# A change to a kernel

A Trainium2 kernel in raw Bass. Each change is traced through the code before it is run; then its result is given, and at the end why.

## The inputs

The reference program's inputs, by name, type and shape:

~~~text
x: float32 [12500, 32]
src: int32 [400000]
dst: int32 [400000]
edge_attr_10: float32 [400000, 10]
edge_attr_3: float32 [400000, 3]
edge_attr_32: float32 [400000, 32]
edge_weight: float32 [400000]
L1_gnn_u: float32 [1, 4]
L1_gnn_m1_g1: float32 [64]
L1_gnn_m1_b1: float32 [64]
L1_gnn_m1_w1: float32 [64, 64]
L1_gnn_m1_c1: float32 [64]
L1_gnn_m1_g2: float32 [64]
L1_gnn_m1_b2: float32 [64]
L1_gnn_m1_w2: float32 [64, 64]
L1_gnn_m1_c2: float32 [64]
L1_gnn_m1_g3: float32 [64]
L1_gnn_m1_b3: float32 [64]
L1_gnn_m1_w3: float32 [64, 64]
L1_gnn_m1_c3: float32 [64]
L1_gnn_m2_g1: float32 [96]
L1_gnn_m2_b1: float32 [96]
L1_gnn_m2_w1: float32 [96, 96]
L1_gnn_m2_c1: float32 [96]
L1_gnn_m2_g2: float32 [96]
L1_gnn_m2_b2: float32 [96]
L1_gnn_m2_w2: float32 [96, 96]
L1_gnn_m2_c2: float32 [96]
L1_gnn_m2_g3: float32 [96]
L1_gnn_m2_b3: float32 [96]
L1_gnn_m2_w3: float32 [96, 32]
L1_gnn_m2_c3: float32 [32]
L2_gnn_w: float32 [4, 32, 32]
L2_gnn_fc_w: float32 [1, 64]
L2_gnn_fc_b: float32 [1]
L2_gnn_bias: float32 [32]
L3_gnn_fc1_w1: float32 [10, 16]
L3_gnn_fc1_w2: float32 [16, 512]
L3_gnn_fc2_w1: float32 [10, 16]
L3_gnn_fc2_w2: float32 [16, 384]
~~~

## The kernel

This version passes the check below. Parts that the changes do not touch are left out, as marked.

~~~python
from contextlib import ExitStack
import numpy as np
import concourse.bass as bass
from concourse import mybir
P = 128
T = 5
SLOTS = 5
N, E, F = 12500, 400000, 32
NB = -(-N // P)
NP = NB * P
GROUPS = E // (P * T)
ITERS = GROUPS // SLOTS
# ... lines 13 to 21 left out
AX = mybir.AxisListType
EPS = 1e-5
SPAN = 16
STRIPS = 3
VT = 294
VR = VT * P
SCAN = VT // STRIPS
LONG = STRIPS * P
assert VR >= NP + E // SPAN and SCAN * STRIPS == VT and SCAN <= P
ONE, FULL = 1, 16
# ... lines 32 to 41 left out
def rep(ap, axis, n):
    a = ap.unsqueeze(axis)
    shape = list(a.shape)
    shape[axis] = n
    return a.broadcast_to(shape)
# ... lines 47 to 78 left out
def half_window_of(nc, eng, m, s, g):
    eng.sem_inc(s["windows"], 1)
# ... lines 81 to 87 left out
    before = further + GROUPS - 1
    dve.wait_ge(s[last], ONE + before + n)
def split_visits_dve(nc, dve, m, s, g, acc, width):
    first, n, further = half_window_of(nc, dve, m, s, g)
    before = further + g
    def add(k, at):
        dve.wait_ge(s["summed"], ONE + before + k + 1)
        dve.wait_ge(s["gained"], ONE + before + k)
        nc.vector.tensor_reduce(m["joined"][:, :], m["ps"][7][:, 0:PIECES * width].rearrange("p (k w) -> p w k", k=PIECES), AX.X, ALU.add
                                ).then_inc(s["added"], 1)
        dve.wait_ge(s["added"], ONE + before + k + 1)
        block = acc[:, bass.ds(at * width, width)]
        nc.vector.tensor_tensor(block, block, m["joined"][:, :], ALU.add).then_inc(s["gained"], 1)
# ... lines 101 to 106 left out
    before = further + g
# ... lines 108 to 141 left out
def stage_windows(nc, m, s):
    with nc.Block() as block:
        @block.vector
        def _(dve):
# ... lines 146 to 155 left out
            dve.wait_ge(s["turned"], ONE + 1)
# ... lines 157 to 190 left out
        def _(pe):
# ... lines 192 to 196 left out
            mm.then_inc(s["turned"], 1)
# ... lines 198 to 212 left out
def turn_keys_pe(nc, m, s, cols):
    for k in range(full_rows(cols)[1]):
# ... lines 215 to 219 left out
        mm.then_inc(s["turned"], 1)
def turn_keys_act(nc, act, m, s, cols):
    whole_tiles, banks = full_rows(cols)
    for k in range(banks):
        act.wait_ge(s["turned"], ONE + k + 1)
# ... lines 225 to 231 left out
        ins.then_inc(s["copied"], 1)
def turn_keys_sp(sp, m, s, cols, to):
    whole_tiles, banks = full_rows(cols)
    sp.wait_ge(s["copied"], ONE + banks)
# ... lines 236 to 272 left out
def stage_setup(nc, m, s):
    with nc.Block() as block:
        @block.sync
        def _(sp):
            sp.dma_start(m["src_int"][:, :], m["src"]).then_inc(s["loaded"], 16)
# ... lines 278 to 300 left out
        def _(dve):
# ... lines 302 to 307 left out
            nc.vector.tensor_scalar(m["before"][:, :], m["ramp"][:, :], m["part"][:, :], None, ALU.is_gt)
# ... lines 309 to 315 left out
            with dve.Fori(0, ITERS) as i:
                for j in range(SLOTS):
# ... lines 318 to 321 left out
                    nc.vector.tensor_tensor(cut(m["hot_high"][j][:, :], t=T), rep(m["high"][:, cols], 2, NB),
                                            rep(m["ramp"][:, 0:NB], 1, T), ALU.is_equal).then_inc(s["hot"], 1)
# ... lines 324 to 330 left out
        def _(pe):
# ... lines 332 to 337 left out
            with pe.Fori(0, ITERS) as i:
                for j in range(SLOTS):
                    pe.wait_ge(s["hot"], ONE + SLOTS * i + j + 1)
                    pe.sem_inc(s["going"], 1)
# ... lines 342 to 357 left out
class Ranks:
# ... lines 359 to 361 left out
    def at(self, i, n):
        return self.per * i + n
# ... lines 364 to 384 left out
    def turn_pe(self, pe, i, n):
# ... lines 386 to 389 left out
        pe.sem_inc(s["going"], 1)
# ... lines 391 to 402 left out
    def look_pe(self, pe, i, n):
# ... lines 404 to 408 left out
        pe.sem_inc(s["going"], 1)
# ... lines 410 to 424 left out
    def place_dve(self, dve, i, n):
        nc, m, s = self.nc, self.m, self.s
        dve.wait_ge(s["rank_picked"], ONE + self.at(i, n) + 1)
        with nc.allow_low_precision(reason="one term of each sum is a whole number below 2 ** 24, the others are zero"):
            nc.vector.tensor_reduce(m["places"][:, self.cols(i, n)], cut(m["picked"][:, :], t=T), AX.X, ALU.add).then_inc(s["rank_placed"], 1)
RANK_SEMS = "rank_hot rank_split rank_low rank_turned rank_looked rank_picked rank_placed"
def stage_convolve(nc, m, s):
    W = F + 1
    x = m["x"][:, :].rearrange("p (b f) -> p b f", f=F)
    ranks = Ranks(nc, m, s, 0, 5, lambda n: m["ps"][RAMP_BANK][:, 0:n])
    def hidden_pe(pe, i, j):
        pe.wait_ge(s["emb_in"][j], 16 * QUARTERS * (i + 1))
        pe.wait_ge(s["bent"], ONE + SLOTS * i + j)
        pe.sem_inc(s["going"], 1)
# ... lines 439 to 449 left out
    with nc.Block() as block:
# ... lines 451 to 515 left out
        def _(pe):
# ... lines 517 to 519 left out
            with pe.Fori(0, ITERS) as i:
                for j in range(SLOTS):
# ... lines 522 to 526 left out
                    pe.wait_ge(s["gathered"][j], 16 * T * (i + 1))
# ... lines 528 to 530 left out
        def _(sp):
# ... lines 532 to 537 left out
            def load(i, j):
                g = SLOTS * i + j
                sp.wait_ge(s["used"][j], ONE + i)
                sp.dma_start(m["index"][j][:, :], m["src"][:, bass.ds(g * T, T)]).then_inc(s["indexed"][j], 16)
# ... lines 542 to 546 left out
            def store(i, j):
# ... lines 548 to 551 left out
                sp.sem_inc(s["going_sp"], 1)
# ... lines 553 to 572 left out
        def _(pool):
            pool.wait_ge(s["stored"], 16)
            with pool.Fori(0, ITERS) as i:
                for j in range(SLOTS):
                    pool.wait_ge(s["indexed"][j], 16 * (i + 1))
                    pool.wait_ge(s["used"][j], ONE + i)
                    pool.sem_inc(s["going"], 1)
                    for t in range(T):
                        nc.gpsimd.indirect_dma_start(
                            out=m["rows"][j][:, t * SPLIT:(t + 1) * SPLIT], out_offset=None, in_=m["split_table"],
                            in_offset=bass.IndirectOffsetOnAxis(ap=m["index"][j][:, t:t + 1], axis=0),
                        ).then_inc(s["gathered"][j], 16)
# ... lines 585 to 638 left out
def stage_edges_first(nc, m, s):
# ... lines 640 to 643 left out
    with nc.Block() as block:
        @block.sync
        def _(sp):
            sp.dma_start(m["x_table"].rearrange("(b p) f -> p b f", p=P), x).then_inc(s["stored"], 16)
            for k, name in enumerate(("m1_w1", "m1_c1", "m1_g1", "m1_b1")):
                sp.dma_start(m["sb_" + name][:, :], m[name]).then_inc(s["weights"], 16)
            def load(i, j):
                g = SLOTS * i + j
                sp.wait_ge(s["turned"][j], ONE + i)
                sp.dma_start(m["index"][j][:, :], m["src"][:, bass.ds(g * T, T)]).then_inc(s["indexed"][j], 16)
# ... lines 654 to 666 left out
        def _(pool):
            pool.wait_ge(s["stored"], 16)
            with pool.Fori(0, ITERS) as i:
                for j in range(SLOTS):
                    pool.wait_ge(s["indexed"][j], 16 * (i + 1))
                    pool.wait_ge(s["turned"][j], ONE + i)
                    pool.sem_inc(s["going"], 1)
                    for t in range(T):
                        nc.gpsimd.indirect_dma_start(
                            out=m["rows"][j][:, t * C2:t * C2 + F], out_offset=None, in_=m["x_table"],
                            in_offset=bass.IndirectOffsetOnAxis(ap=m["index"][j][:, t:t + 1], axis=0),
                        ).then_inc(s["gathered"][j], 16)
        @block.vector
        def _(dve):
# ... lines 681 to 700 left out
            def flip(i, j):
                k = j % 2
                dve.wait_ge(s["turned"][j], ONE + i + 1)
                dve.wait_ge(s["multiplied"], ONE + (SLOTS * i + max(j - 1, 0)))
# ... lines 705 to 726 left out
        def _(act):
            roots_act(nc, act, s, 1, m["bn"][0:C2, 1:2])
            act.wait_ge(s["biased"], ONE + 1)
            with act.Fori(0, ITERS) as i:
                for j in range(SLOTS):
                    g = SLOTS * i + j
                    act.wait_ge(s["multiplied"], ONE + g + 1)
# ... lines 734 to 742 left out
        def _(pe):
# ... lines 744 to 753 left out
            def turn(i, j):
                pe.wait_ge(s["gathered"][j], 16 * T * (i + 1))
                pe.wait_ge(s["attr_in"][j], 16 * (i + 1))
                pe.wait_ge(s["flipped"], ONE + SLOTS * i + j)
                pe.sem_inc(s["going"], 1)
# ... lines 759 to 761 left out
                mm.then_inc(s["turned"][j], 1)
            def multiply(i, j):
# ... lines 764 to 766 left out
                pe.sem_inc(s["going"], 1)
                flipped = m["flipped"][j % 2]
                nc.tensor.matmul(m["ps"][4][0:H, :], m["w"][0:C2, 0:H], flipped[:, 0:512], start=True, stop=True)
                nc.tensor.matmul(m["ps"][5][0:H, 0:P], m["w"][0:C2, 0:H], flipped[:, 512:],
                                 start=True, stop=True).then_inc(s["multiplied"], 1)
# ... lines 772 to 800 left out
def stage_edges_second(nc, m, s):
    W = H + 1
# ... lines 803 to 805 left out
    there = lambda i, j, ahead: not isinstance(i, int) or 0 <= SLOTS * i + j + ahead < GROUPS
    at = lambda i, j, ahead: (i + (j + ahead) // SLOTS, (j + ahead) % SLOTS)
# ... lines 808 to 818 left out
    def products_pe(pe, i, j):
# ... lines 820 to 823 left out
        pe.sem_inc(s["going"], 1)
# ... lines 825 to 974 left out
def stage_nodes(nc, m, s):
    W = H + 1
    SW = SLAB * P
    with nc.Block() as block:
# ... lines 979 to 989 left out
        def _(act):
            roots_act(nc, act, s, 1, m["bn3"][0:H, 1:2])
            with act.Fori(0, SLABS) as i:
                act.wait_ge(s["turned"], ONE + i)
# ... lines 994 to 1017 left out
        def _(dve):
# ... lines 1019 to 1033 left out
            with dve.Fori(0, SLABS) as i:
                dve.wait_ge(s["turned"], ONE + i + 1)
# ... lines 1036 to 1087 left out
        def _(pe):
# ... lines 1089 to 1093 left out
            with pe.Fori(0, SLABS) as i:
                pe.wait_ge(s["slab"], ONE + i + 1)
                pe.wait_ge(s["flipped"], ONE + i)
                pe.sem_inc(s["going"], 1)
# ... lines 1098 to 1101 left out
                mm.then_inc(s["turned"], 1)
                pe.wait_ge(s["flipped"], ONE + i + 1)
                pe.wait_ge(s["agg_out"], ONE + i)
                pe.sem_inc(s["going"], 1)
# ... lines 1106 to 1108 left out
            for layer in range(3):
# ... lines 1110 to 1118 left out
                with pe.Fori(0, NCHUNKS) as c:
                    cols = bass.ds(c * CHUNK, CHUNK)
                    pe.wait_ge(s["lifted"], ONE + layer * NCHUNKS + c)
                    pe.sem_inc(s["going"], 1)
# ... lines 1123 to 1129 left out
            with pe.Fori(0, SLABS) as i:
                pe.wait_ge(s["slab"], ONE + SLABS + i + 1)
                pe.wait_ge(s["added"], ONE + i)
                pe.sem_inc(s["going"], 1)
# ... lines 1134 to 1137 left out
def stage_attention_tables(nc, m, s):
    with nc.Block() as block:
# ... lines 1140 to 1159 left out
        def _(pe):
# ... lines 1161 to 1166 left out
            with pe.Fori(0, SLABS) as i:
                pe.wait_ge(s["slab"], ONE + i + 1)
                pe.wait_ge(s["flipped"], ONE + i)
                pe.sem_inc(s["going"], 1)
# ... lines 1171 to 1173 left out
                mm.then_inc(s["turned"], 1)
                pe.wait_ge(s["flipped"], ONE + i + 1)
                pe.wait_ge(s["logits_out"], ONE + i)
                pe.sem_inc(s["going"], 1)
# ... lines 1178 to 1192 left out
        def _(act):
            with act.Fori(0, SLABS) as i:
                act.wait_ge(s["turned"], ONE + i)
                nc.scalar.copy(m["x_slab"][:, :], m["x"][:, bass.ds(i * SLAB * F, SLAB * F)]).then_inc(s["slab"], 1)
                act.wait_ge(s["turned"], ONE + i + 1)
# ... lines 1198 to 1201 left out
        def _(dve):
# ... lines 1203 to 1246 left out
            turned = m["ps"][4][:, 0:STRIPS * SCAN].rearrange("p (c q) -> p q c", q=SCAN)
            by_strip = lambda a: a[:, :].rearrange("p (q c) -> p q c", c=STRIPS)
            link(nc.vector.tensor_copy(by_strip(m["row_keys"]), turned))
# ... lines 1250 to 1260 left out
def stage_attention_scatter(nc, m, s):
# ... lines 1262 to 1266 left out
    def turned_further_dve(dve, i, j):
        _, n, further = half_window_of(nc, dve, m, s, SLOTS * i + j)
        dve.wait_ge(s["key_in"][j], 16 * (i + 1))
        with dve.If(n > 1):
# ... lines 1271 to 1275 left out
            dve.sem_inc(s["going_dve"], 1)
    def rows_dve(dve, i, j):
# ... lines 1278 to 1281 left out
        for k, (first, last) in enumerate(OF_BANK):
            whole = banks(j, k)[:, 0:(last - first) * OWN].rearrange("p (t k c) -> p t c k", k=PIECES, c=XA)
            ins = nc.vector.tensor_reduce(rows[:, first:last, :], whole, AX.X, ALU.add)
        ins.then_inc(s["joined"], 1)
    def own_pe(pe, i, j):
# ... lines 1287 to 1289 left out
        if not (isinstance(i, int) and g < 2):
            pe.wait_ge(s["joined"], ONE + g - 1)
        pe.sem_inc(s["going"], 1)
# ... lines 1293 to 1296 left out
        with pe.If(n > 1), pe.Fori(1, n) as k:
            w = nc.s_assert_within(first + k, 0, HALF_WINDOWS - 1, skip_runtime_bounds_check_because="visits end in the last window")
            pe.wait_ge(s["more_turned"], ONE + further + k)
            pe.sem_inc(s["going"], 1)
# ... lines 1301 to 1304 left out
    with nc.Block() as block:
        @block.sync
        def _(sp):
            def load(i, j):
                g = SLOTS * i + j
                if not (isinstance(i, int) and g < 3):
                    sp.wait_ge(s["joined"], ONE + g - 1)
                sp.sem_inc(s["going_sp"], 1)
# ... lines 1313 to 1339 left out
        def _(pool):
            with pool.Fori(0, ITERS) as i:
                for j in range(SLOTS):
                    pool.wait_ge(s["joined"], ONE + SLOTS * i + j + 1)
                    pool.wait_ge(s["place_now"][j], ONE + i + 1)
                    pool.sem_inc(s["going_pool"], 1)
                    for t in range(T):
                        nc.gpsimd.indirect_dma_start(
                            out=m["rows_dram"], out_offset=bass.IndirectOffsetOnAxis(ap=m["place_now"][j][:, t:t + 1], axis=0),
                            in_=m["rows"][j][:, t * XA:(t + 1) * XA], in_offset=None,
# ... lines 1350 to 1358 left out
def stage_attention_weigh(nc, m, s):
# ... lines 1360 to 1366 left out
    def weigh(eng, j, first, last):
        v, first, last = first // SPAN, first % SPAN, (last - 1) % SPAN + 1
        return eng.tensor_tensor(m["weighed"][j][:, v * SPAN * HF:(v + 1) * SPAN * HF].rearrange("p (h f e) -> p e h f", h=HEADS, f=F)[:, first:last],
                                 rep(of_tiles(j)[:, v, first:last, 0:F], 2, HEADS), rep(logits(j)[:, v, first:last], 3, F), ALU.mult)
    def tops_dve(dve, i, j):
        n = VSLOTS * i + j
        dve.wait_ge(s["row_in"][j], 16 * (i + 1))
        nc.vector.tensor_reduce(of_heads(m["most"][j][:, :]), of_tiles(j)[:, :, :, F:XA].rearrange("p v e h -> p v h e"), AX.X, ALU.max
                                ).then_inc(s["most"], 1)
        dve.wait_ge(s["own_in"][j], 16 * VG * (i + 1))
        for v in range(VG):
            ins = nc.vector.tensor_tensor(logits(j)[:, v], of_tiles(j)[:, v, :, F:XA], rep(m["own"][j][:, v * HEADS:(v + 1) * HEADS], 1, SPAN), ALU.add)
# ... lines 1379 to 1388 left out
        for v in range(VG):
            ins = nc.vector.tensor_tensor(logits(j)[:, v], logits(j)[:, v], rep(m["tops"][:, bass.ds(n * VH + v * HEADS, HEADS)], 1, SPAN), ALU.subtract)
        ins.then_inc(s["shifted"], 1)
    def sums_dve(dve, i, j):
# ... lines 1393 to 1395 left out
        nc.vector.tensor_reduce(of_heads(now("totals", n)), logits(j).rearrange("p v e h -> p v h e"), AX.X, ALU.add).then_inc(s["totalled"], 1)
# ... lines 1397 to 1399 left out
        nc.vector.tensor_reduce(m["vec"][j][:, :].rearrange("p (v w) -> p v w", v=VG),
                                m["weighed"][j][:, :].rearrange("p (v w e) -> p v w e", v=VG, w=HF), AX.X, ALU.add).then_inc(s["summed"], 1)
    with nc.Block() as block:
# ... lines 1403 to 1411 left out
        def _(pool):
            def owns(i, j):
                pool.wait_ge(s["source_now"][j], ONE + i + 1)
                pool.wait_ge(s["rows_free"][j], ONE + i)
                pool.sem_inc(s["going_pool"], 1)
                for v in range(VG):
                    nc.gpsimd.indirect_dma_start(
                        out=m["own"][j][:, v * HEADS:(v + 1) * HEADS], out_offset=None, in_=m["own_dram"],
                        in_offset=bass.IndirectOffsetOnAxis(ap=m["source_now"][j][:, v:v + 1], axis=0),
                    ).then_inc(s["own_in"][j], 16)
            def part(i, j):
# ... lines 1423 to 1426 left out
            with pool.Fori(0, VITERS - 1) as i:
                for j in range(VSLOTS):
                    part(i, j)
# ... lines 1430 to 1432 left out
            for j in range(VSLOTS):
                part(VITERS - 1, j)
# ... lines 1435 to 1477 left out
def stage_attention_tops(nc, m, s):
# ... lines 1479 to 1481 left out
    def widen(link, most, keys, before, after, same, length):
        d = 1
        while d < length:
            link(nc.vector.tensor_tensor(same[:, d:length], keys[:, d:length], keys[:, 0:length - d], ALU.not_equal))
            link(nc.vector.tensor_scalar(same[:, d:length], same[:, d:length], -BIG, None, ALU.mult))
            apart = rep(same[:, d:length], 1, HEADS) if len(most.shape) == 3 else same[:, d:length]
# ... lines 1488 to 1493 left out
    with nc.Block() as block:
        @block.vector
        def _(dve):
            link = Chain(dve, s["step"])
            dve.wait_ge(s["turned"], ONE + 1)
# ... lines 1499 to 1529 left out
        def _(pe):
# ... lines 1531 to 1533 left out
            mm.then_inc(s["turned"], 1)
# ... lines 1535 to 1553 left out
def stage_attention_unite(nc, m, s):
    W = HF + HEADS
# ... lines 1556 to 1558 left out
    def scale_dve(dve, i, j):
# ... lines 1560 to 1565 left out
        for v in range(VG):
            nc.vector.tensor_scalar(m["hot"][j][:, v * 2 * P:(v + 1) * 2 * P], m["ramp_two"][:, :], m["row_keys"][:, bass.ds(n * VG + v, 1)], None, ALU.is_equal)
            nc.vector.tensor_tensor(rows[:, v, 0:HF].rearrange("p (h f) -> p h f", f=F),
                                    m["vec"][j][:, v * HF:(v + 1) * HF].rearrange("p (h f) -> p h f", f=F), rep(factors[:, v], 2, F), ALU.mult)
        nc.vector.tensor_tensor(rows[:, :, HF:W], now("totals", n).rearrange("p (v h) -> p v h", h=HEADS), factors, ALU.mult
                                ).then_inc(s["scaled"], 1)
    def add_dve(dve, i, j):
        n = VSLOTS * i + j
        dve.wait_ge(s["summed"], ONE + n + 1)
        for v in range(VG):
            dve.sem_inc(s["windows"], 1)
            word = dve.value_load(m["first_row"][0:1, bass.ds(n * VG + v, 1)], min_val=0, max_val=NB - 1)
            b = nc.s_assert_within(word, 0, NB - 1, skip_runtime_bounds_check_because="a block's number")
            blocks = m["acc"][:, bass.ds(b * W, 2 * W)]
            dve.wait_ge(s["added"], ONE + n * VG + v)
            nc.vector.tensor_tensor(blocks, blocks, sums(j, v), ALU.add).then_inc(s["added"], 1)
    def products_pe(pe, i, j):
# ... lines 1583 to 1586 left out
        pe.sem_inc(s["going"], 1)
# ... lines 1588 to 1592 left out
    with nc.Block() as block:
        @block.sync
        def _(sp):
# ... lines 1596 to 1601 left out
            with sp.Fori(1, VITERS) as i:
                for j in range(VSLOTS):
                    sp.wait_ge(s["scaled"], ONE + VSLOTS * (i - 1) + j + 1)
                    sp.sem_inc(s["going_sp"], 1)
# ... lines 1606 to 1610 left out
        def _(dve):
# ... lines 1612 to 1628 left out
            with dve.Fori(0, SLABS) as i:
                dve.wait_ge(s["turned"], ONE + i)
                sums = m["acc"][:, bass.ds(i * SLAB * W, SLAB * W)].rearrange("p (b w) -> p b w", w=W)
                for h in range(HEADS):
                    ins = nc.vector.tensor_tensor(
                        m["slab"][:, :].rearrange("p (b f) -> p b f", b=SLAB)[:, :, h * F:(h + 1) * F],
                        sums[:, :, h * F:(h + 1) * F],
                        rep(m["total"][:, bass.ds(i * SLAB * HEADS, SLAB * HEADS)].rearrange("p (b h) -> p b h", h=HEADS)[:, :, h], 2, F),
# ... lines 1637 to 1643 left out
            link(nc.vector.tensor_tensor(cubed(m["x"]), cubed(m["x"]), rep(m["sb_bias"][:, :], 1, NB), ALU.add))
            layer_norm(nc, dve, link, s, 1, cubed(m["x"]), cubed(m["tmp"]), m["mean"][:, :], m["root"][:, :])
        @block.scalar
        def _(act):
            with act.Fori(0, SLABS) as i:
                act.wait_ge(s["turned"], ONE + i + 1)
# ... lines 1650 to 1654 left out
        def _(pe):
# ... lines 1656 to 1662 left out
            with pe.Fori(0, SLABS) as i:
                pe.wait_ge(s["slab"], ONE + i + 1)
                pe.wait_ge(s["flipped"], ONE + i)
                pe.sem_inc(s["going"], 1)
                for b in range(SLAB):
                    mm = nc.tensor.transpose(m["ps"][b // 4][:, b % 4 * P:(b % 4 + 1) * P], m["slab"][:, b * P:(b + 1) * P], m["ident"][:, :])
                mm.then_inc(s["turned"], 1)
                pe.wait_ge(s["flipped"], ONE + i + 1)
                pe.wait_ge(s["result_out"], ONE + i)
                pe.sem_inc(s["going"], 1)
# ... lines 1673 to 1676 left out
U8, K16 = 8, 16
EMB = 10
SCALE1 = 1.0 / (EMB ** 0.5 * K16 ** 0.5 * (4 * U8) ** 0.5)
SCALE2 = 1.0 / (EMB ** 0.5 * K16 ** 0.5 * (2 * U8) ** 0.5)
# ... lines 1681 to 1696 left out
def stage_directions(nc, m, s):
    with nc.Block() as block:
        @block.sync
        def _(sp):
# ... lines 1701 to 1710 left out
            for dotted in range(2):
                for u in range(U8):
                    rows = m["w_second"][K16 * u:K16 * (u + 1), 4 * U8 * dotted:4 * U8 * (dotted + 1)]
                    for k in range(2):
                        part = m["conv_w2"][:, (1 - k) * P:(2 - k) * P].rearrange("k (o e n) -> k o e n", e=2, n=U8)[:, :, dotted, u]
                        sp.dma_start(rows[:, k * U8:(k + 1) * U8], part, allow_slow_non_contiguous=True).then_inc(s["weights"], 16)
                    part = m["conv_w2"][:, 256 + 64 * dotted:320 + 64 * dotted].rearrange("k (o n) -> k o n", n=U8)[:, :, u]
                    sp.dma_start(rows[:, 2 * U8:3 * U8], part, allow_slow_non_contiguous=True).then_inc(s["weights"], 16)
# ... lines 1719 to 1721 left out
            sp.dma_start(m["x_table"].rearrange("(b p) f -> p b f", p=P), m["tmp"][:, :].rearrange("p (b f) -> p b f", f=F)).then_inc(s["stored"], 16)
# ... lines 1723 to 1726 left out
        def _(dve):
# ... lines 1728 to 1737 left out
            link(nc.vector.tensor_scalar(m["part_at"][:, :], m["starts"][:, :], m["part"][:, :], None, ALU.add))
# ... lines 1739 to 1750 left out
            link(nc.vector.tensor_reduce(m["length"][:, :], m["squared"][:, 0:COLS * 3].rearrange("p (c k) -> p c k", k=3), AX.X, ALU.add))
            reciprocal_root(nc, dve, link, s, 1, m["length"][:, :])
            link(nc.vector.tensor_tensor(dirs, dirs, rep(m["length"][:, :], 2, 3), ALU.mult))
# ... lines 1754 to 1760 left out
            link(nc.vector.tensor_copy(m["unit_int"][:, P:P + 1], m["part"][:, :]))
# ... lines 1762 to 1766 left out
            link(nc.vector.tensor_copy(place, m["part"][:, :]))
# ... lines 1768 to 1774 left out
def stage_tensor_product(nc, m, s):
    W = F
    CHUNKS = 4
    blocks = lambda: m["u"][:, :].rearrange("p (t b w) -> p t b w", t=T, b=4)
    axes = lambda j: m["axes"][j][:, :].rearrange("p (t c) -> p t c", c=3)
# ... lines 1780 to 1789 left out
    def at(i, j, off):
        return i + (j + off) // SLOTS, (j + off) % SLOTS
    def there(i, j, off):
        return not isinstance(i, int) or 0 <= SLOTS * i + j + off < GROUPS
    def hot(g, k):
        return nc.vector.scalar_tensor_tensor(cut(m["onehot_more"][:, :], t=T), rep(m["keys"][:, bass.ds(T * g, T)], 2, P),
                                              m["starts"][:, bass.ds(k, 1)], rep(m["ramp"][:, :], 1, T), ALU.subtract, ALU.is_equal)
    def words_of(eng, g):
        eng.sem_inc(s["windows"], 1)
        word = eng.value_load(m["window"][32:33, bass.ds(g, 1)], min_val=0, max_val=2 ** 30)
        block = lambda v: nc.s_assert_within(v, 0, HALF_WINDOWS - 1, skip_runtime_bounds_check_because="a half window's number")
        visits = lambda v: nc.s_assert_within(v, 0, NB, skip_runtime_bounds_check_because="a group's visits")
        return block(word & 255), visits((word >> 15) & 127), block(word >> 22), visits((word >> 8) & 127)
    def turn_words(eng, i, j):
        g = SLOTS * i + j
        if isinstance(i, int) and not 0 <= g < GROUPS:
            first, n, _ = half_window_of(nc, eng, m, s, g + 2 if g < 0 else g - 3)
            return first, n, first, n
        return words_of(eng, g)
    def sp_group(sp, i, j, again):
        g = SLOTS * i + j
        if again:
            sp.wait_ge(s["copied"][j], ONE + i)
        sp.dma_start(m["index"][j][:, :], m["src"][:, bass.ds(g * T, T)]).then_inc(s["indexed"][j], 16)
        if again or j >= 3:
            sp.wait_ge(s["owned"], ONE + g - 1)
        sp.dma_start(m["hot_turned"][j % 3][:, :], m["turned_dram"][bass.ds(g, 1)].rearrange("g p e -> (g p) e")).then_inc(s["turned_in"][j], 16)
        if again:
            sp.wait_ge(s["gated"], ONE + g - SLOTS + 1)
        sp.dma_start(m["key_row"][j % 3][:, :], key_row_of(m, g, "dst_rows")).then_inc(s["key_in"][j], 16)
        sp.dma_start(m["axes"][j][:, :], m["dirs_dram"][:, bass.ds(g * 3 * T, 3 * T)]).then_inc(s["axes_in"][j], 16)
        sp.dma_start(m["strength"][j][:, :], m["edge_weight"][:, bass.ds(g * T, T)]).then_inc(s["axes_in"][j], 16)
        if again:
            sp.wait_ge(s["doubled"], ONE + CHUNKS * (g - SLOTS + 1))
        for k, name in enumerate(("h1", "h2")):
            sp.dma_start(m[name][j][:, :],
                         m["hidden_dram"][bass.ds(g, 1), K16 * k:K16 * (k + 1), :].rearrange("g h e -> (g h) e").unsqueeze(0).broadcast_to([U8, K16, T * P])
                         ).then_inc(s["hidden_in"][j], 16)
        if again:
# ... lines 1829 to 1834 stand in the diff
        rows = m["rows_x"][j][:, :].rearrange("p (t b w) -> p t b w", t=T, b=4)
        nc.scalar.copy(blocks()[:, :, :, K16:K16 + U8], rows).then_inc(s["copied"][j], 1)
    def act_hot(act, i, j):
        g = SLOTS * i + j
        act.wait_ge(s["hot_in"][j], 16 * (i + 1))
        if not (isinstance(i, int) and g < 2):
            act.wait_ge(s["first_summed"], ONE + g - 1)
        nc.scalar.copy(m["onehot"][j % 3][:, :], m["hot_half"][j][:, :]).then_inc(s["hot_whole"], 1)
    def act_flip(act, i, j, half):
        act.wait_ge(s["turned"], ONE + 2 * (SLOTS * i + j) + half + 1)
# ... lines 1845 to 1854 left out
    def act_turn(act, i, j):
# ... lines 1856 to 1864 left out
            act_tanh(act, *at(i, j, -2))
        if there(i, j, 1):
            act_flip(act, *at(i, j, 1), 1)
        if there(i, j, 0):
            act_units(act, i, j, 1)
        if there(i, j, -1):
# ... lines 1871 to 1890 stand in the diff
            dve.wait_ge(s["hidden_in"][j], 32 * (i + 1))
        for pair in range(2):
            dve.wait_ge(s["brackets"], ONE + CHUNKS * (SLOTS * i + j) + 2 * half + pair + 1)
            nc.vector.tensor_tensor(m["first"][2 * half + pair][:, :].rearrange("p (k e) -> p k e", k=2), bank_pair(4 + 2 * pair, width),
                                    rep(m["h1"][j][:, columns(half)], 1, 2), ALU.mult).then_inc(s["weighted"], 1)
    def dve_second(dve, i, j, half):
        width = HALVES[half][1]
        for pair in range(2):
            dve.wait_ge(s["spread"], ONE + CHUNKS * (SLOTS * i + j) + 2 * half + pair + 1)
            nc.vector.tensor_tensor(m["second"][pair][:, :].rearrange("p (k e) -> p k e", k=2)[:, :, columns(half)],
                                    bank_pair(4 + 2 * pair, width), rep(m["h2"][j][:, columns(half)], 1, 2),
                                    ALU.mult).then_inc(s["doubled"], 1)
    def dve_totals(dve, i, j):
        g = SLOTS * i + j
        r, out = axes(j), returned()
# ... lines 1906 to 1909 left out
        dve.wait_ge(s["prepared"], ONE + (min(g + 4, GROUPS) if isinstance(i, int) else g + 4))
        nc.vector.tensor_tensor(along, out[:, :, 1:4, 0:K16], rep(r, 3, K16), ALU.mult).then_inc(s["along"], 1)
        nc.vector.tensor_tensor(vectors, rep(out[:, :, 0, K16:K16 + U8], 2, 3), rep(r, 3, U8), ALU.mult).then_inc(s["vector_parts"], 1)
        dve.wait_ge(s["along"], ONE + g + 1)
        nc.vector.tensor_reduce(summed, along.rearrange("p t c w -> p t w c"), AX.X, ALU.add).then_inc(s["totalled"], 1)
        dve.wait_ge(s["vector_parts"], ONE + g + 1)
        nc.vector.tensor_tensor(vectors, vectors, out[:, :, 1:4, K16:K16 + U8], ALU.add).then_inc(s["vectored"], 1)
        dve.wait_ge(s["totalled"], ONE + g + 1)
        nc.vector.tensor_tensor(cut(m["unbounded"][:, :], t=T), summed, out[:, :, 0, 0:K16], ALU.add).then_inc(s["summed_up"], 1)
    def dve_bound(dve, i, j):
# ... lines 1920 to 1922 left out
        nc.vector.tensor_tensor(rows[:, :, 0:K16], cut(m["bounded"][:, :], t=T), rep(m["strength"][j][:, :], 2, K16),
                                ALU.mult).then_inc(s["gated"], 1)
    def dve_rows(dve, i, j):
# ... lines 1926 to 1929 left out
        nc.vector.tensor_tensor(rows[:, :, K16:ST].rearrange("p t (w c) -> p t c w", c=3),
                                m["vectors"][:, :].rearrange("p (t c w) -> p t c w", t=T, c=3),
                                rep(rows[:, :, 0:U8], 2, 3), ALU.mult).then_inc(s["edge_rows"], 1)
    def dve_turned_further(dve, i, j, n):
        def turned(k):
            return nc.vector.tensor_scalar(m["turned_more"][:, :], m["key_row"][j % 3][:, :], m["part_at"][:, k], None, ALU.is_equal)
        with dve.If(n > 1):
            _, visits, further = half_window_of(nc, dve, m, s, SLOTS * i + j)
            dve.wait_ge(s["key_in"][j], 16 * (i + 1))
            turned(slice(1, 2)).then_inc(s["more_turned"], 1)
            with dve.If(visits > 2), dve.Fori(2, visits) as k:
                dve.wait_ge(s["more_owned"], ONE + further + k - 1)
                turned(bass.ds(k, 1)).then_inc(s["more_turned"], 1)
            dve.wait_ge(s["more_owned"], ONE + further + visits - 1)
            dve.sem_inc(s["going_dve"], 1)
# ... lines 1945 to 1957 left out
        add = dve_add
# ... lines 1959 to 1967 left out
    def dve_turn(dve, i, j):
# ... lines 1969 to 1972 left out
        if there(i, j, 1):
            dve_front(dve, *at(i, j, 1))
# ... lines 1975 to 1982 left out
        if there(i, j, -3):
            dve_further_visits(dve, *at(i, j, -3), n)
        if there(i, j, -2):
            dve_bound(dve, *at(i, j, -2))
            dve_rows(dve, *at(i, j, -2))
        if there(i, j, 0):
# ... lines 1989 to 1994 stand in the diff
        for chunk in range(CHUNKS):
            if chunk % 2 == 0 and not (isinstance(i, int) and g == 0):
                pe.wait_ge(s["doubled"], ONE + CHUNKS * (g - 1) + 2 * half + chunk // 2 + 1)
            rows = slice(32 * ((chunk - 1) % 4), 32 * ((chunk - 1) % 4) + 32)
            mm = nc.tensor.matmul(m["ps"][4 + chunk][:, 0:HALVES[half][1]], m["w_tensor"][rows, chunk * P:(chunk + 1) * P],
                                  m["u_turned"][j % 3][rows, columns(half)], start=True, stop=True)
# ... lines 2001 to 2040 left out
    def pe_turn_inputs(pe, i, j, half):
        g = SLOTS * i + j
        pe.wait_ge(s["prepared"], ONE + g + 1)
# ... lines 2044 to 2047 left out
        mm.then_inc(s["turned"], 1)
# ... lines 2049 to 2066 left out
    def pe_further_visits(pe, i, j, n):
        with pe.If(n > 1):
# ... lines 2069 to 2072 left out
            pe.sem_inc(s["going"], 1)
# ... lines 2074 to 2077 left out
    def pe_own(pe, i, j, first):
# ... lines 2079 to 2083 left out
        pe.sem_inc(s["going"], 1)
# ... lines 2085 to 2088 left out
    def pe_own_further(pe, i, j, n):
        g = SLOTS * i + j
        of_block = lambda b: m["x_pieces"][:, bass.ds(b * OWN, OWN)]
        with pe.If(n > 1):
            begin, visits, further = half_window_of(nc, pe, m, s, g)
            with pe.Fori(1, visits) as k:
                b = nc.s_assert_within(begin + k, 0, HALF_WINDOWS - 1, skip_runtime_bounds_check_because="visits end in the last window")
                pe.wait_ge(s["more_turned"], ONE + further + k)
                pe.sem_inc(s["going"], 1)
# ... lines 2098 to 2127 left out
            pe_brackets(pe, *at(i, j, 1), 0)
        if there(i, j, -2):
            pe_first_visit(pe, *at(i, j, -2))
        if there(i, j, 2):
            pe_own_further(pe, *at(i, j, 2), n_ahead)
    with nc.Block() as block:
        @block.sync
        def _(sp):
            for j in range(SLOTS):
                sp_group(sp, 0, j, False)
            with sp.Fori(1, ITERS) as i:
                for j in range(SLOTS):
                    sp_group(sp, i, j, True)
            sp.wait_ge(s["all_added"], ONE + 1)
            sp.dma_start(m["tmp"][HALF_P:P, :], m["acc"][0:HALF_P, NB * W:HALF_WINDOWS * W]).then_inc(s["halves_in"], 16)
            sp.dma_start(m["tmp"][0:HALF_P, W:NB * W], m["acc"][HALF_P:P, NB * W:(HALF_WINDOWS - 1) * W]).then_inc(s["halves_in"], 16)
            sp.wait_ge(s["finished"], ONE + 1)
            sp.dma_start(m["out"], m["x"][:, :]).then_inc(s["stored"], 16)
# ... lines 2146 to 2161 stand in the diff
            act_turn(act, -1, SLOTS - 1)
            for j in range(SLOTS):
                act_turn(act, 0, j)
            with act.Fori(0, (ITERS - 2) // ROUNDS) as r:
                for i in rounds_of(r):
                    for j in range(SLOTS):
# ... lines 2168 to 2170 left out
            for j in range(3):
                act_turn(act, ITERS, j)
            roots_act(nc, act, s, 1, m["root"][:, :])
        @block.vector
        def _(dve):
            nc.vector.memset(m["acc"][:, :], 0.0).then_inc(s["added_up"], 1)
# ... lines 2177 to 2182 stand in the diff
            with dve.Fori(0, (ITERS - 2) // ROUNDS) as r:
                for i in rounds_of(r):
                    for j in range(SLOTS):
                        dve_turn(dve, i, j)
            for j in range(SLOTS):
                dve_turn(dve, ITERS - 1, j)
# ... lines 2189 to 2217 left out
def build(nc, d):
    with ExitStack() as ctx:
        m = dict(d)
        m["hidden_dram"] = nc.dram_tensor("hidden_dram", (GROUPS, 2 * K16, T * P), F32, kind="Internal").ap()
# ... lines 2222 to 2240 left out
        def sems(stage, plain, slotted=""):
# ... lines 2242 to 2245 left out
            def sem(name, slot=""):
# ... lines 2247 to 2251 left out
                elif name not in FROM_ZERO:
                    nc.sync.sem_inc(taken[-1], ONE)
# ... lines 2254 to 2265 left out
        sb("part", 1); sb("scrap", 64, I32, parts=1); sb("ramp", P); sb("starts", NB); sb("ident", P); sb("before", P); sb("ones", P); sb("attr_sum", 2 * F)
# ... lines 2267 to 2275 left out
        with ExitStack() as scope:
# ... lines 2277 to 2298 left out
            with ExitStack() as turns:
                hot_tiles(turns, BF16)
                with ExitStack() as inner:
# ... lines 2302 to 2304 left out
                    stage_windows(nc, m, sems("window", "loaded step extremes turned counted prefixed tabled stored"))
                with ExitStack() as inner:
# ... lines 2307 to 2309 left out
                    stage_keys(nc, m, sems("keys", "loaded step keyed worded stored turned copied key_out"))
                with ExitStack() as inner:
                    m["rows"] = [inner.enter_context(nc.sbuf_tensor(f"rows{j}", [P, T * SPLIT], BF16)) for j in range(SLOTS)]
                    m["index"] = [inner.enter_context(nc.sbuf_tensor(f"index{j}", [P, T], I32)) for j in range(SLOTS)]
# ... lines 2314 to 2318 left out
                    sb("w_hidden", 2 * K16, into=inner); sb("x_split", NB * SPLIT, BF16, into=inner); sb("joined", WIDE, into=inner)
                    rank_tiles(inner, RANKED[0])
                    stage_convolve(nc, m, sems("conv", RANK_SEMS + " to_root rooted going going_sp step cleared scaled gained stored windows first_hot more_hot summed added all_added halves_in "
                                               "weights_in scaled_hidden bent", "gathered indexed used emb_in hidden hidden_out key_in hot_turned hot_out turned_out src_row_in"))
            with ExitStack() as inner:
# ... lines 2324 to 2326 left out
                slots("rows", T * C2); slots("index", T, I32); slots("a1", T * P, parts=H)
# ... lines 2328 to 2332 left out
                stage_edges_first(nc, m, sems("first", RANK_SEMS + " step to_root rooted going stored weights node_sums totals rowed columns folded shifted biased multiplied flipped lifted a1_made counted", "gathered indexed turned attr_in a1_out src_row_in"))
            ranking.close()
            with ExitStack() as inner:
                slots("rows", T * H); slots("pieces", T * PIECES * (H + 1), BF16); slots("a1", T * P, parts=H + 1)
                sb("square_acc", T * H, into=inner); sb("lift2", T * H, into=inner); sb("rest", T * H, into=inner); sb("joined", H + 1, into=inner)
# ... lines 2338 to 2342 left out
        with ExitStack() as inner:
# ... lines 2344 to 2358 left out
            stage_nodes(nc, m, sems("nodes", "step to_root rooted going weights cleared turned slab product bent lifted biased turned_back summed totals folded w3_made w3_out flipped agged agg_out measured shifted added unmarked marked numbered scattered"))
# ... lines 2360 to 2364 left out
        with ExitStack() as scope:
            sb("row_pieces", HALF_WINDOWS * PIECES * XA, BF16, into=scope); sb("part_at", NB, into=scope)
            with ExitStack() as inner:
# ... lines 2368 to 2372 left out
                stage_attention_tables(nc, m, sems(
                    "tables", "weights stored step vectors_made vectors_out slab flipped going turned logits logits_out own_done marked halves_in "
                    "last_made last_turned carried carry_turned keyed keys_turned"))
            with ExitStack() as inner:
# ... lines 2377 to 2381 left out
                stage_attention_scatter(nc, m, sems("att_scatter", "going going_sp going_dve going_pool windows owned joined more_owned more_turned",
                                                    "turned_in key_in place_now scattered"))
        with ExitStack() as inner:
# ... lines 2385 to 2387 left out
            stage_attention_weigh(nc, m, sems("att_weigh", "going_pool most sums owned bent topped shifted exped weighed pool_weighed totalled summed",
                                              "row_in own_in source_now rows_free vec_out"))
        with ExitStack() as inner:
# ... lines 2391 to 2395 left out
            stage_attention_tops(nc, m, sems("att_tops", "step turned edged edges_turned rowed edges_back fallen turned_back made"))
        with ExitStack() as inner:
            W = HF + HEADS
# ... lines 2399 to 2402 left out
            stage_attention_unite(nc, m, sems("att_unite", "to_root rooted weights step going going_sp slab turned flipped result result_out windows numbered scaled summed added",
                                              "vec_in"))
        attention.close()
        with ExitStack() as scope:
# ... lines 2407 to 2416 left out
            with ExitStack() as inner:
                for name, cols, dt in (("index", T, I32), ("axes", T * 3, F32), ("strength", T, F32), ("h1", T * P, F32), ("h2", T * P, F32), ("rows_x", T * F, F32),
# ... lines 2419 to 2425 left out
                for name, cols in (("u", T * P), ("outputs", T * P), ("dots", T * 48), ("summed", T * K16),
                                   ("unbounded", T * K16), ("bounded", T * K16), ("vectors", T * 24)):
                    sb(name, cols, into=inner)
                m["along"] = m["dots"]
                sb("acc", HALF_WINDOWS * F, into=inner)
                stage_tensor_product(nc, m, sems(
                    "tp", "hot_whole halves_in all_added going_sp going_dve joined owned more_owned more_turned step to_root rooted finished stored added_up going going_pool multiplied prepared turned flipped brackets weighted "
                    "unit_sums units_out spread doubled contracted outputs_out returned along vector_parts totalled vectored summed_up bounded gated edge_rows "
                    "windows first_summed first_added more_hot summed added", "gathered indexed axes_in hidden_in copied key_in hot_in turned_in"))
# ... lines 2435 to 2437 left out
def laid_out(x, src, dst, edge_attr_10, edge_attr_3, edge_attr_32, edge_weight, **w):
# ... lines 2439 to 2445 left out
    out = dict(
        x_in=np.ascontiguousarray(x_in.reshape(NB, P, F).transpose(1, 0, 2).reshape(P, -1)),
        src=by_group(src), dst=by_group(dst), pairs=by_group(np.stack([src, dst], 1)),
        src_rows=np.ascontiguousarray(np.asarray(src).reshape(GROUPS, P, T).transpose(0, 2, 1).reshape(GROUPS, -1)),
# ... lines 2450 to 2464 left out
    t1 = np.asarray(w["L3_gnn_fc1_w2"]).reshape(K16, 4, 2 * U8, U8).transpose(1, 2, 3, 0)
    big = np.zeros((P, 4, U8, K16), np.float32)
# ... lines 2467 to 2471 left out
    t2 = np.asarray(w["L3_gnn_fc2_w2"]).reshape(K16, 6, U8, U8).transpose(0, 1, 3, 2)
    out["conv_w2"] = np.ascontiguousarray(np.concatenate(
        [np.concatenate([t2[:, 0], t2[:, 1]], 2).reshape(K16, -1), np.concatenate([t2[:, 2], t2[:, 3]], 2).reshape(K16, -1),
         t2[:, 4].reshape(K16, -1), t2[:, 5].reshape(K16, -1)], 1))
    out["conv_hidden"] = np.ascontiguousarray(np.concatenate([w["L3_gnn_fc1_w1"], w["L3_gnn_fc2_w1"]], 1))
    return {k: np.ascontiguousarray(v) for k, v in out.items()}
_INTERNAL = dict(sorted_pairs=((E, 2), I32), x_table=((NP, F), F32), window_dram=((GROUPS, 1), I32),
# ... lines 2479 to 2493 left out
~~~

## The check

Each version is built for the chip and then run in the instruction-level simulator with its race detector on. The run must end, and the outputs must be finite and agree with the reference within bounds. A version can fail by a data race, a semaphore race, a deadlock, NaN or inf, wrong values, a read of memory that it has not written, or a refusal by the build. The simulator fills memory that was never written with NaN and refuses most reads of bytes that still belong to an earlier tile. The race detector takes semaphore waits and drains, with what follows from them, as order. Queue order serves between TensorE's matmuls and transposes, except in the row-tile case below; on another engine it does not order a compute instruction's write after an earlier compute instruction's read, whatever the distance. It also counts as data races, when nothing orders them, two engines on one PSUM bank and 32-partition quadrant, reads included; two matmuls from different row tiles of one tiling mode into one bank and quadrant; and two Pool instructions in which different Q7 cores both read or both write the same 16 partitions, the cores being counted from each operand's start partition. A wait on an engine's compute instruction covers its earlier compute instructions. Most reads of SBUF or PSUM bytes last written under another tensor's name are refused, padding included.

## Change 1, to the kernel above

~~~diff
--- before.py
+++ after.py
@@ -1829,6 +1829,28 @@
             sp.wait_ge(s["hot_whole"], ONE + g - SLOTS + 1)
             sp.sem_inc(s["going_sp"], 1)
         sp.dma_start(m["hot_half"][j][:, :], m["hot_dram"][bass.ds(g, 1)].rearrange("g p e -> (g p) e")).then_inc(s["hot_in"][j], 16)
+    def pool_gather(pool, i, j):
+        pool.wait_ge(s["indexed"][j], 16 * (i + 1))
+        pool.wait_ge(s["copied"][j], ONE + i)
+        pool.sem_inc(s["going_pool"], 1)
+        for t in range(T):
+            nc.gpsimd.indirect_dma_start(
+                out=m["rows_x"][j][:, t * F:(t + 1) * F], out_offset=None, in_=m["x_table"],
+                in_offset=bass.IndirectOffsetOnAxis(ap=m["index"][j][:, t:t + 1], axis=0),
+            ).then_inc(s["gathered"][j], 16)
+    def pool_prepare(pool, i, j):
+        g = SLOTS * i + j
+        u, r = blocks(), axes(j)
+        part = m["dots"][:, :].rearrange("p (t c w) -> p t c w", t=T, c=3)
+        pool.wait_ge(s["copied"][j], ONE + i + 1)
+        pool.wait_ge(s["axes_in"][j], 32 * (i + 1))
+        pool.wait_ge(s["joined"], ONE + g + 1)
+        nc.gpsimd.tensor_tensor(part, u[:, :, 0:3, K16:2 * K16], rep(r, 3, K16), ALU.mult).then_inc(s["multiplied"], 1)
+        nc.gpsimd.tensor_tensor(u[:, :, 0:3, 0:K16], rep(u[:, :, 3, K16:2 * K16], 2, 3), rep(r, 3, K16), ALU.mult).then_inc(s["multiplied"], 1)
+    def pool_turn(pool, i, j):
+        if there(i, j, 4):
+            pool_gather(pool, *at(i, j, 4))
+        pool_prepare(pool, i, j)
     def act_inputs(act, i, j):
         act.wait_ge(s["gathered"][j], 16 * T * (i + 1))
         act.wait_ge(s["turned"], ONE + 2 * (SLOTS * i + j))
@@ -1871,20 +1893,16 @@
             act_hot(act, *at(i, j, -1))
         if there(i, j, 2):
             act_inputs(act, *at(i, j, 2))
-    def dve_front(dve, i, j):
-        g = SLOTS * i + j
-        u, r = blocks(), axes(j)
-        part = m["dots"][:, :].rearrange("p (t c w) -> p t c w", t=T, c=3)
-        dve.wait_ge(s["copied"][j], ONE + i + 1)
+    def dve_join(dve, i, j):
+        g = SLOTS * i + j
         dve.wait_ge(s["owned"], ONE + g + 1)
+        dve.wait_ge(s["turned"], ONE + 2 * g)
         nc.vector.tensor_reduce(m["u"][:, :].rearrange("p (b w) -> p b w", w=F)[:, :, K16 + U8:F],
                                 m["ps"][0][:, 0:T * OWN].rearrange("p (b k w) -> p b w k", k=PIECES, w=U8), AX.X, ALU.add).then_inc(s["joined"], 1)
-        dve.wait_ge(s["joined"], ONE + g + 1)
-        dve.wait_ge(s["axes_in"][j], 32 * (i + 1))
-        nc.vector.tensor_tensor(part, u[:, :, 0:3, K16:2 * K16], rep(r, 3, K16), ALU.mult).then_inc(s["multiplied"], 1)
-        nc.vector.tensor_tensor(u[:, :, 0:3, 0:K16], rep(u[:, :, 3, K16:2 * K16], 2, 3), rep(r, 3, K16), ALU.mult)
-        dve.wait_ge(s["multiplied"], ONE + g + 1)
-        nc.vector.tensor_reduce(u[:, :, 3, 0:K16], part.rearrange("p t c w -> p t w c"), AX.X, ALU.add).then_inc(s["prepared"], 1)
+    def dve_front(dve, i, j):
+        g = SLOTS * i + j
+        dve.wait_ge(s["multiplied"], ONE + 2 * (g + 1))
+        nc.vector.tensor_reduce(blocks()[:, :, 3, 0:K16], m["dots"][:, :].rearrange("p (t c w) -> p t w c", t=T, c=3), AX.X, ALU.add).then_inc(s["prepared"], 1)
     def dve_first(dve, i, j, half):
         width = HALVES[half][1]
         if half == 0:
@@ -1989,6 +2007,7 @@
             dve_second(dve, i, j, 0)
         if there(i, j, 2):
             dve_turned_further(dve, *at(i, j, 2), n_ahead)
+            dve_join(dve, *at(i, j, 2))
     def pe_brackets(pe, i, j, half):
         g = SLOTS * i + j
         pe.wait_ge(s["flipped"], ONE + 2 * g + half + 1)
@@ -2146,16 +2165,15 @@
             sp.wait_ge(s["stored"], 16)
         @block.gpsimd
         def _(pool):
-            with pool.Fori(0, ITERS) as i:
+            for j in range(4):
+                pool_gather(pool, 0, j)
+            for j in range(SLOTS):
+                pool_turn(pool, 0, j)
+            with pool.Fori(1, ITERS - 1) as i:
                 for j in range(SLOTS):
-                    pool.wait_ge(s["indexed"][j], 16 * (i + 1))
-                    pool.wait_ge(s["copied"][j], ONE + i)
-                    pool.sem_inc(s["going_pool"], 1)
-                    for t in range(T):
-                        nc.gpsimd.indirect_dma_start(
-                            out=m["rows_x"][j][:, t * F:(t + 1) * F], out_offset=None, in_=m["x_table"],
-                            in_offset=bass.IndirectOffsetOnAxis(ap=m["index"][j][:, t:t + 1], axis=0),
-                        ).then_inc(s["gathered"][j], 16)
+                    pool_turn(pool, i, j)
+            for j in range(SLOTS):
+                pool_turn(pool, ITERS - 1, j)
         @block.scalar
         def _(act):
             act_inputs(act, 0, 0)
@@ -2177,6 +2195,7 @@
             dve.wait_ge(s["added_up"], ONE + 1)
             _, n, _ = half_window_of(nc, dve, m, s, 0)
             dve_turned_further(dve, 0, 0, n)
+            dve_join(dve, 0, 0)
             dve_turn(dve, -1, SLOTS - 1)
             for j in range(SLOTS):
                 dve_turn(dve, 0, j)
~~~

### Trace

1. The diff, hunk by hunk.
   - Hunk 1 adds `pool_gather` (`rows_x[j]`, `index[j]`, `indexed`, `copied`, `gathered`), `pool_prepare` (writes `dots` and `u[:, :, 0:3, 0:K16]`, reads `u` and `axes[j]`, raises `multiplied` twice) and `pool_turn` (gather for group g+4, then prepare for g).
   - Hunk 2 splits `dve_front` into `dve_join` (PSUM bank 0 to `u` columns 24:32, raises `joined`, new wait on `turned`) and a short `dve_front` (waits `multiplied`, reduces `dots`, raises `prepared`).
   - Hunk 3 puts `dve_join` for group g+2 at the end of `dve_turn` g.
   - Hunk 4 replaces the Pool loop: four gathers, then `pool_turn` for all groups.
   - Hunk 5 adds `dve_join(dve, 0, 0)` before the first `dve_turn`.

2. Is each group handled once? GROUPS = 400000/640 = 625, ITERS = 125. Pool gathers groups 0 to 3, then g+4 in turn g, guarded by `there`, so the last gather is 624, in turn 620. In the Fori over 1 to 123, the largest group reached is 5*123+4+4 = 623. Joins run 0, then 1 in turn -1, then g+2 in turn g, up to 624 in turn 622. The counts close.

3. Is the count on `multiplied` right? Pool raises it by 2 per group, and `dve_front` waits `ONE + 2 * (g + 1)`. For group 0 that is ONE+2, for 2 it is ONE+6, for 624 it is ONE+1250. Both products are covered before the reduce, so this closes.

4. The single buffer `u`: can group g overwrite g-1 before TensorE reads it? `dve_join` waits `ONE + 2 * g` on `turned`, which counts two halves per group, so both halves of g-1 are transposed. Pool waits on `joined` for g, so its write of columns 0:16 follows those transposes too. The ScalarE copy into columns 16:24 waits on the same `turned` count in `act_inputs`. Pool's own reads of g-1 precede `multiplied`, `prepared` and then `turned`. Closed.

5. `m["along"] = m["dots"]`: does Pool overwrite it while VectorE uses it in `dve_totals`? `dve_totals` waits for g+4 on `prepared`, so totals for g-2 need `dve_front` of g+1, which is in turn g. The call line of `dve_totals` is left out. If it stands in turn g after that front, join g+2 at the end of the turn follows it, and a wait on `joined` covers VectorE's earlier instructions. In turn g+1 the front of g+2 precedes totals g-1, whose `prepared` wait orders the write after the read of `dots`. No fault shows here.

6. Operands on Pool: `dots`, `u` and `axes` are SBUF tensors, and PSUM bank 0 stays with VectorE. The Trainium skill (GPSIMD Engine Reference) forbids PSUM to that engine and gives elementwise work to its own 16 partitions per core. All operands start at the same partition. The two products write disjoint bytes, and the second reads columns 16:32 of block 3, which the first only leaves alone. Legal as printed.

7. Can the join at the end of turn g stall? It waits for `owned` of g+2 and both transposes of g+1. `dve_front` of g+1 is already issued in turn g, and the further visits of g+2 stand just before the join. TensorE's own ordering is partly left out, so this point alone settles nothing, but no printed line makes it circular.

8. Can the new Pool order stall? Formerly Pool only gathered, and no arithmetic stood behind a late index in Pool's stream. Now `pool_turn` runs `pool_gather(pool, *at(i, j, 4))` before `pool_prepare(pool, i, j)`, so the products for g stand in Pool's stream behind the waits for g+4. First trips:
   - Turn 0: gather 4 waits `indexed[4]` at 16. SP raises it in its first round, whose `again` waits are off; for j = 3 and 4 it waits on `owned` at ONE+2 and ONE+3.
   - Turn 1: gather 5 waits `indexed[0]` at 32. SP needs only `copied[0]` at ONE+1 before this DMA, which is at the head of `sp_group(1, 0)`.
   - Turn 2: `at(0, 2, 4)` is (1, 1), group 6. Gather 6 waits `indexed[1]` at 32, and that DMA is in `sp_group(1, 1)`, behind all of `sp_group(1, 0)`.

9. What must SP pass inside `sp_group(1, 0)`, group 5? With `again` true the printed line is `sp.wait_ge(s["gated"], ONE + g - SLOTS + 1)`, that is ONE+1. So group 0 must be gated. `gated` is raised in `dve_bound`, which `dve_turn` calls as `dve_bound(dve, *at(i, j, -2))`. Group 0 is bound in turn 2: `at(0, 2, -2)` is (0, 0).

10. Does VectorE reach turn 2 without Pool's turn 2? Turn 1 calls `dve_front(dve, *at(i, j, 1))`, group 2. Its first line waits on `multiplied` at ONE+6. Pool turns 0 and 1 supply ONE+4 only; the missing two come from `pool_prepare` of group 2, queued after gather 6.
   The ring is: VectorE in turn 1 waits for Pool's products of group 2; Pool waits in gather 6 for `indexed[1]` = 32; SP waits in group 5 for `gated` = ONE+1; `gated` is raised by VectorE in turn 2.

11. Can something break the ring? A second source of `multiplied` would have to exist; the diff removes VectorE's increment, and no printed line of this stage raises it except Pool's two. Another raise of `gated` would be needed before turn 2; the printed one is the product at the end of `dve_bound`. Reordering of streams does not help: the SP wait precedes the next index DMA in the same stream, and the prepare waits sit behind the gather's on Pool. The first SP round cannot supply the second increment of `indexed[1]`, as it issues one index DMA per slot.

12. Middle trip as a check of the arithmetic: prepare g needs index g+4, which needs SP past group g+3, whose wait is `gated` at ONE+g-1, so group g-2 bound, in VectorE turn g. The front of g is in turn g-1. The ring is one turn short for every g from 2 to 620 and does not depend on speed.

13. Weighing: buffer ordering in steps 4 and 5 shows no printed race, and operands are legal. The ring of steps 8 to 10 is met on every schedule, at group 2 of the tensor product stage. The forecast is that VectorE, Pool and SP wait on each other for ever there. The remaining doubt lies in hidden lines that might raise an earlier race.

Verdict before the run: it deadlocks (chance of passing: 3 in 100).

### Result

The version deadlocked.

~~~text
DeadlockException: Deadlock detected!
simulate(): machine quiescent with 8 timeline(s) still parked — deadlock:
  Core 0: PE waits for DVE, DVE waits for PL, PL waits for SP, SP waits for PE.
  The program has branches, so an instruction said to be still to come may never run.
  Core 0: PE is stuck at I-19189 (EventSemaphore, just before kernel.py:2066): tp_prepared (Sem118) is 1 and must be >= 2. DVE I-13235 (TensorReduce, kernel.py:1905) would add 1, but DVE is stuck at it; 24 more instructions would add to it.
  Core 0: DVE is stuck at I-13235 (TensorReduce, kernel.py:1905): tp_multiplied (Sem117) is 1 and must be >= 3. PL I-12146 (TensorTensor, kernel.py:1848) would add 1, but comes 12 instructions after I-12127, where PL is stuck; 29 more instructions would add to it.
  Core 0: PL is stuck at I-12127 (EventSemaphore, just before kernel.py:1837): tp_indexed4 (Sem153) is 0 and must be >= 16. SP I-11789 (DMACopy, kernel.py:1813) would add 16, but comes 7 instructions after I-11782, where SP is stuck; 1 more instruction would add to it.
  Core 0: SP is stuck at I-11782 (DMACopy, kernel.py:1816): tp_owned (Sem106) is 2 and must be >= 3. PE I-19212 (Matmult, kernel.py:2105) would add 1, but comes 14 instructions after I-19189, where PE is stuck; 23 more instructions would add to it.
  Core 0: ACT is stuck at I-12433 (TensorCopy, kernel.py:1867): tp_turned (Sem119) is 1 and must be >= 2. PE I-19192 (Matmult, kernel.py:2066) would add 1, but comes 3 instructions after I-1
~~~

## Trying a fix

Pool waits in `pool_gather` of group 4 for `tp_indexed4` at 16, ahead of the products of group 0 that DVE needs (`tp_multiplied` 1, needs 3). SP stands in group 3 at `tp_owned` 2, needs 3, so group 1 must be owned; PE raises that only after `tp_prepared` 2, group 0's front. The ring closes in turn 0, before the group 2 of trace step 10; the ACT line is cut. `pool_gather(pool, *at(i, j, 4))` set it off. Swapping the two calls would not do: gather h needs SP past group h-1, so `gated` of h-6, raised in DVE turn h-4 behind the front of h-3. So the products of h-3 must precede gather h. Gathering g+2 before preparing g supplies exactly that; the prologue then gathers groups 0 and 1.

~~~diff
--- before.py
+++ after.py
@@ -1849,6 +1849,6 @@
         nc.gpsimd.tensor_tensor(u[:, :, 0:3, 0:K16], rep(u[:, :, 3, K16:2 * K16], 2, 3), rep(r, 3, K16), ALU.mult).then_inc(s["multiplied"], 1)
     def pool_turn(pool, i, j):
-        if there(i, j, 4):
-            pool_gather(pool, *at(i, j, 4))
+        if there(i, j, 2):
+            pool_gather(pool, *at(i, j, 2))
         pool_prepare(pool, i, j)
     def act_inputs(act, i, j):
@@ -2166,5 +2166,5 @@
         @block.gpsimd
         def _(pool):
-            for j in range(4):
+            for j in range(2):
                 pool_gather(pool, 0, j)
             for j in range(SLOTS):
~~~

Group 0's products now follow gathers 0 to 2, whose indices wait on nothing. Gather 4 follows the products of group 1, and gather 6 those of group 3, which let VectorE gate group 0. Each of the 625 groups is still gathered once, and no storage is added. The remaining risk is `dve_join` at the end of a turn: its `turned` wait meets left-out TensorE order, and a race there may have been hidden. That looks likely sound. Chance of passing: 80 in 100.

The patched version passed the check.

The run confirms that products and gathers in this order end, with the moved join free of races; the patched version was not run on a chip. The patch cures the fault and keeps the products on Pool. It gives up gather lead: two groups ahead of the products, not four. The other place is `sp_group`, where index DMAs stand behind earlier groups' waits; neither hunk was tested alone.

## Why change 1 failed

The deciding rule, from the code and the message, is that an engine's stream stops at an unmet wait, so everything queued behind a prefetch inherits the waits that the prefetch's input needs.

Before the change Pool only gathered and VectorE made the products itself, so a late gather 4 held back no product of group 0.

A chip would hang too: the Trainium skill (Debugging Trainium Hangs) lists unsatisfiable semaphore waits as a cause. Not run.

The trace in hindsight. The verdict was right, but through a different ring; the real one closes two groups earlier. Step 8 found the core, products queued behind the g+4 gather, and printed the `owned` wait at ONE+2, but never followed it.

Step 8, "SP raises it in its first round": `tp_indexed4` stayed 0.

Step 8, "SP needs only `copied[0]` at ONE+1": the index DMA of group 5 also lies behind the first round's `owned` waits for j = 3 and 4, and SP never passed the first of them.

Step 10, "Pool turns 0 and 1 supply ONE+4 only": Pool supplied none; "VectorE in turn 1" was in turn -1, at the front of group 0.

Step 13, "at group 2": group 0. The same step's "VectorE, Pool and SP wait on each other" leaves out TensorE, which stands in the reported ring between SP and VectorE.

The `gated` ring of steps 9 to 12 follows from printed lines but was never reached. In the patched version gather g+2 needs `gated` of g-4, raised in VectorE turn g-2, which needs products only up to g-1, and those now come first. Steps 5 and 7 leaned on left-out lines; the passing run settles both doubts only for the simulator.

To carry over. When work moves onto a queue behind a prefetch, trace the prefetch's input through its issuing engine from the very first group, including start-up waits such as `j >= 3`, and check that none needs the work now queued behind it.
